# A change to a kernel

A Trainium2 kernel in raw Bass. Each change is traced through the code before it is run; then its result is given, and at the end why.

## The inputs

From the reference program:

~~~python
kernel_name = 'mk_seq_postln_d1_jaxref_r8_02c4b4'
_drawn_inputs = setup_inputs
def setup_inputs(seed: int=0):
    np.random.seed(seed)
    _w = jnp.asarray
    def _L0_attn_setup():
        import jax, jax.numpy as jnp
        import numpy as np
        DIM = 128
        HEADS = 16
        DIM_HEAD = DIM // HEADS
        LATENT = DIM // 4
        SCALE = DIM_HEAD ** (-0.5)
        key = jax.random.key(seed)
        ks = jax.random.split(key, 8)
        B, S = (2, 256)
        init = lambda k, shape, fan_in: jax.random.normal(k, shape, jnp.float32) * fan_in ** (-0.5)
        return {'x': jax.random.normal(ks[0], (B, S, DIM), jnp.float32), 'Wq': init(ks[1], (DIM, DIM), DIM), 'bq': jnp.zeros((DIM,), jnp.float32), 'Wl': init(ks[2], (DIM, LATENT), DIM), 'bl': jnp.zeros((LATENT,), jnp.float32), 'Wk': init(ks[3], (LATENT, DIM), LATENT), 'bk': jnp.zeros((DIM,), jnp.float32), 'Wv': init(ks[4], (LATENT, DIM), LATENT), 'bv': jnp.zeros((DIM,), jnp.float32), 'Wo': init(ks[5], (DIM, DIM), DIM), 'bo': jnp.zeros((DIM,), jnp.float32)}
    _L0_attn_in = _L0_attn_setup()
    def _L0_ffn_setup():
        import jax, jax.numpy as jnp
        import numpy as np
        B, L, H, E, FF, C = (4, 256, 128, 8, 512, 2)
        key = jax.random.key(seed)
        ks = jax.random.split(key, 6)
        s = 0.02
        return {'x': jax.random.normal(ks[0], (B, L, H), dtype=jnp.float32), 'Wg': jax.random.normal(ks[1], (H, E), dtype=jnp.float32) * s, 'W1': jax.random.normal(ks[2], (E, H, FF), dtype=jnp.float32) * s, 'b1': jnp.zeros((E, FF), dtype=jnp.float32), 'W2': jax.random.normal(ks[3], (E, FF, H), dtype=jnp.float32) * s, 'b2': jnp.zeros((E, H), dtype=jnp.float32)}
    _L0_ffn_in = _L0_ffn_setup()
    _d = {'L0_attn_x': _L0_attn_in['x'], 'L0_attn_Wq': _L0_attn_in['Wq'], 'L0_attn_bq': _L0_attn_in['bq'], 'L0_attn_Wl': _L0_attn_in['Wl'], 'L0_attn_bl': _L0_attn_in['bl'], 'L0_attn_Wk': _L0_attn_in['Wk'], 'L0_attn_bk': _L0_attn_in['bk'], 'L0_attn_Wv': _L0_attn_in['Wv'], 'L0_attn_bv': _L0_attn_in['bv'], 'L0_attn_Wo': _L0_attn_in['Wo'], 'L0_attn_bo': _L0_attn_in['bo'], 'L0_ffn_Wg': _L0_ffn_in['Wg'], 'L0_ffn_W1': _L0_ffn_in['W1'], 'L0_ffn_b1': _L0_ffn_in['b1'], 'L0_ffn_W2': _L0_ffn_in['W2'], 'L0_ffn_b2': _L0_ffn_in['b2']}
    _x0 = _d['L0_attn_x']
    _d['L0_attn_x'] = jax.random.normal(jax.random.fold_in(jax.random.key(seed), 1), (16, 256, 128), dtype=_x0.dtype)
    del _x0
    return _d
def setup_inputs(seed=0):
    import zlib
    import numpy as np
    out = dict(_drawn_inputs(seed))
    spreads = {'L0_attn_bq': (0.0, 0.436),
     'L0_attn_bl': (0.0, 0.1),
     'L0_attn_bk': (0.0, 0.8),
     'L0_attn_bv': (0.0, 0.1),
     'L0_attn_bo': (0.0, 0.1),
     'L0_ffn_b1': (0.0, 0.427),
     'L0_ffn_b2': (0.0, 0.1)}
    factors = {}
    for name, (base, spread) in spreads.items():
        noise = np.random.default_rng([zlib.crc32(name.encode()), seed]).standard_normal(out[name].shape)
        drawn = base * np.exp(spread * noise) if base else spread * noise
        out[name] = jnp.asarray(drawn.astype(out[name].dtype))
    for name, factor in factors.items():
        out[name] = (out[name] * factor).astype(out[name].dtype)
    return out
~~~

## The kernel

This version passes the check below. Parts that the changes do not touch are left out, as marked.

~~~python
from contextlib import ExitStack
import concourse.bass as bass
from concourse import mybir
P = 128
ALU = mybir.AluOpType
ACT = mybir.ActivationFunctionType
AX = mybir.AxisListType.X
F32 = mybir.dt.float32
F32R = mybir.dt.float32r
BF16 = mybir.dt.bfloat16
F16 = mybir.dt.float16
I32 = mybir.dt.int32
U32 = mybir.dt.uint32
BATCHES, SEQ, D = 16, 256, 128
HEADS, DH, LATENT = 16, 8, 32
EXPERTS, FF = 8, 512
TOKENS = BATCHES * SEQ
CAPACITY = TOKENS * 2 // EXPERTS
TILES = TOKENS // P
PAIRS = BATCHES // 2
NPART = TILES * EXPERTS
SCALE = DH ** -0.5
EPS = 1e-5
NR = NG = 4
# ... lines 25 to 31 stand in the diff
HOT_PARTS = [TILES // tiles for tiles in HOT_TILES]
EARLY_TURN = (1, 6)
BLOCKS = [[(0, 2)], [(2, 4), (6, 2)]]
TURN_CHUNK = 3
ID_BASE = TOKENS // 2
LAG = 12
T_COLS, LANES = 4, 4
# ... lines 39 to 52 stand in the diff
        at.setdefault(step, []).append((job, 0))
# ... lines 54 to 60 stand in the diff
    for n in range(1, PAIRS):
        for job, step in PREP_STEP.items():
            at.setdefault(32 * (n - 1) + step, []).append((job, n))
        for side in range(2):
# ... lines 65 to 69 left out
        bank = BANK[job[0]]
# ... lines 71 to 75 left out
def due(step, offset):
    b, rest = divmod(step - offset, HEADS)
    return b if rest == 0 and 0 <= b < BATCHES else None
# ... lines 79 to 81 left out
    def next(self):
        self.value += 1
        return self.value
def passed(engine, waits):
    engine.sem_inc(waits, 1)
def post_ln_layer(nc, x, Wq, bq, Wl, bl, Wk, bk, Wv, bv, Wo, bo, Wg, W1, b1, W2, b2, out):
    with ExitStack() as ctx:
        def sb(name, shape, dt=F32):
            return ctx.enter_context(nc.sbuf_tensor(name, shape, dt))
        def psum(name, shape):
            return ctx.enter_context(nc.psum_tensor(name, shape, F32))
        def sem(name):
            return ctx.enter_context(nc.semaphore(name))
# ... lines 95 to 98 left out
        ps_second = banks[:, 5:7]
        ps_pv = banks[:, 7].rearrange("p (r i) -> p r i", r=2)
        ps_up, ps_turn = banks[:, 0:4], banks[:, 4]
        ps_a = ps_job[:, 0]
# ... lines 103 to 109 stand in the diff
        wlk, wlv = sb("wlk", [P, P]), sb("wlv", [P, GATED])
        wo, wg, woT = sb("wo", [P, GATED]), sb("wg", [P, EXPERTS]), sb("woT", [P, P])
        bl_col, bias_in_cols, bias_cols = sb("bl_col", [LATENT, 1]), sb("bias_in_cols", [P, 4]), sb("bias_cols", [P, 2])
# ... lines 113 to 115 left out
        b1_rows, b1_cols = sb("b1_rows", [EXPERTS * FBLK, P]), sb("b1_cols", [P, EXPERTS * FBLK])
        b2_all = sb("b2_all", [P, EXPERTS, D])
        rows = sb("rows", [P, TILES, GATED])
        xT = sb("xT", [P, 2 * SEQ])
        kq_full = sb("kq_full", [P, 2, 2 * SEQ])
        k_full, q_full = kq_full[:, 0], kq_full[:, 1]
        k_hi, k_lo = sb("k_hi", [P, 2 * SEQ], F32R), sb("k_lo", [P, 2 * SEQ], F32R)
# ... lines 123 to 127 left out
        k_pad = sb("k_pad", [P, 2, LANES, T_COLS, 2 * SEQ], F32R)
# ... lines 129 to 134 left out
        o_nat, oT = sb("o_nat", [P, 2, D]), sb("oT", [P, SEQ])
        stats, mv_all = sb("stats", [P, 2, 6]), sb("mv_all", [P, TILES, 2])
        var_eps, rstd = sb("var_eps", [P, 2]), sb("rstd", [P, TILES])
        neg_lg, inverse = sb("neg_lg", [P, 2 * EXPERTS]), sb("inverse", [P, 2 * EXPERTS])
        k_flat = k_pad[:, 0].rearrange("p c t j -> p (c t j)")
        wq_in, wl_in, kv_in, bias_in, out_in, late_in = (
            sem(name) for name in ("wq_in", "wl_in", "kv_in", "bias_in", "out_in", "late_in"))
        x_in = [sem(f"x_in{i}") for i in range(2)]
        ident_made, consts_set, zeroed = sem("ident_made"), sem("consts_set"), sem("zeroed")
        centring_made, gate_made, gate_kept = sem("centring_made"), sem("gate_made"), sem("gate_kept")
        keys_zeroed = [[sem(f"keys_zeroed{i}{c}") for c in range(LANES)] for i in range(2)]
# ... lines 146 to 150 left out
        wlT_copied, wlk_copied, wlv_copied, biases_copied = (
            sem(name) for name in ("wlT_copied", "wlk_copied", "wlv_copied", "biases_copied"))
# ... lines 153 to 161 stand in the diff
        stack_k_in = [[sem(f"stack_k_in{i}{c}") for c in range(LANES)] for i in range(2)]
        shift_in = [sem(f"shift_in{c}") for c in range(LANES)]
        first_full, first_free = sem("first_full"), sem("first_free")
# ... lines 165 to 167 left out
        pool_waits, act_waits = sem("pool_waits"), sem("act_waits")
        indices_set, linked_step = sem("indices_set"), sem("linked_step")
        y_added, var_made, rstd_made, rows_made, lg_made = (
            sem(name) for name in ("y_added", "var_made", "rstd_made", "rows_made", "lg_made"))
        neg_made, powered, plus_made, gates_made, rows_stored = (
# ... lines 173 to 180 stand in the diff
        above, n_above = sb("above", [P, 3]), sb("n_above", [P, 1])
        lo_hi, bounds = sb("lo_hi", [P, 2, EXPERTS]), sb("bounds", [P, 2, EXPERTS])
        hi_col = sb("hi_col", [P, 1])
        part_i, col_i = sb("part_i", [P, 2], I32), sb("col_i", [P, 2, P], I32)
        part_f = sb("part_f", [P, 2])
# ... lines 186 to 197 stand in the diff
        token_i, token_id = sb("token_i", [P, TILES], I32), sb("token_id", [P, TILES])
        def by_group(flat):
# ... lines 200 to 209 left out
        w1_buf = sb("w1_buf", [P, 2, FF])
# ... lines 211 to 214 left out
        w1_hi, w1_lo = (k_flat[:, 1024 * i:1024 * (i + 1)].rearrange("p (s f) -> p s f", s=2)
                        for i in range(2))
# ... lines 217 to 221 left out
        tensor_step, vector_step = sem("tensor_step"), sem("vector_step")
# ... lines 223 to 225 left out
        w1_in, w2_in = ([sem(f"{name}{i}") for i in range(2)] for name in ("w1_in", "w2_in"))
        w1_hi_made, w1_cut, taken_hi_made = sem("w1_hi_made"), sem("w1_cut"), sem("taken_hi_made")
# ... lines 228 to 246 left out
        def copied_out(engine, job):
            engine.wait_ge(job_free[BANK[job[0]]], NUMBER[job] + 1)
# ... lines 249 to 253 left out
        def q_rows(term):
            return slice(32 * term, 32 * term + 32)
        def k_rows(term, c):
# ... lines 257 to 271 stand in the diff
                sp.dma_start(rows[:, 4 * pair:4 * pair + 4, 0:D], x_tiled[:, 4 * pair:4 * pair + 4]
                             ).then_inc(x_in[pair % 2], 16)
            load_x(0)
            sp.dma_start(wq_nat[:], Wq).then_inc(wq_in, 16)
            for i, row in enumerate((bq, bk)):
                for half in range(2):
# ... lines 278 to 284 stand in the diff
                for term in (0, 1):
                    sp.dma_start(q_stack[q_rows(term), 0, side].bitcast(F32), q_hi[:, cols].bitcast(F32)
                                 ).then_inc(first_q_in[side], 16)
                sp.wait_ge(first_q_cut, side + 1)
                sp.dma_start(q_stack[q_rows(2), 0, side].bitcast(F32), q_lo[:, cols].bitcast(F32)
                             ).then_inc(first_q_in[side], 16)
# ... lines 291 to 303 stand in the diff
                sp.dma_start(q_stack[ROWS_1 + c:ROWS_1 + c + 1, b // 2 % 2, b % 2].bitcast(F32),
                             shift_t[:, c].bitcast(F32)).then_inc(shift_in[c], 16)
            def stack_q(pair, side):
                if pair > 1:
                    sp.wait_ge(second_full, 32 * (pair - 1))
# ... lines 309 to 330 left out
            for g in range(LANES * BATCHES):
                pair, ago = divmod(g, 2 * LANES)
# ... lines 333 to 340 stand in the diff
                    elif ago >= 4:
# ... lines 342 to 380 left out
        def _(pool):
# ... lines 382 to 386 left out
            def zero_keys(i, c):
                for t in range(T_COLS):
                    ins = g.memset(k_pad[:, i, c, t].bitcast(F32), 0.0)
                ins.then_inc(keys_zeroed[i][c], 1)
            for c in (1, 3):
                zero_keys(0, c)
# ... lines 393 to 401 stand in the diff
                for side in range(2):
                    for j in range(2):
                        ins = g.memset(v_ones[:, i, side, j], 0.0)
            ins.then_inc(zeroed, 1)
# ... lines 406 to 440 left out
            def split(pair, job, full, hi, lo_, rounded, cut):
                copied_out(pool, (job, pair))
                if job == "q":
                    for sem_in in first_q_in if pair == 1 else stack_q_in[(pair - 1) % 2]:
# ... lines 445 to 451 stand in the diff
                pool.wait_ge(rounded, pair)
                g.tensor_tensor(lo_[:], full, hi[:].bitcast(F32), ALU.subtract).then_inc(cut, 1)
            def normalise_rows(b):
                these = rows[:, 2 * b:2 * b + 2, D:GATED]
# ... lines 456 to 464 left out
                g.tensor_scalar(neg_lg[:], lg[:, 2 * b:2 * b + 2].rearrange("p t e -> p (t e)"), -1.0, 80.0,
                                ALU.mult, ALU.min).then_inc(neg_made, 1)
                for i in range(2):
                    tile = 2 * b + i
# ... lines 469 to 478 stand in the diff
            g.iota(col_i[:, 0], pattern=[[0, 16], [1, EXPERTS]], base=0, channel_multiplier=0).then_inc(indices_set, 1)
            g.iota(col_i[:, 1], pattern=[[1, 16], [0, EXPERTS]], base=0, channel_multiplier=0).then_inc(indices_set, 1)
            g.iota(iota32_i[:], pattern=[[1, 32]], base=0, channel_multiplier=0).then_inc(indices_set, 1)
            g.iota(token_i[:], pattern=[[P, TILES]], base=-ID_BASE, channel_multiplier=1).then_inc(indices_set, 1)
            g.memset(ones_b[:], 1.0).then_inc(indices_set, 1)
# ... lines 484 to 490 stand in the diff
                if pair > 1:
                    normalise_rows(2 * pair - 4)
                copy_v(pair)
                if pair > 1:
# ... lines 495 to 500 stand in the diff
                ids = token_id[:, ts].unsqueeze(2).unsqueeze(3).to_broadcast([P, HOT_TILES[0], GROUPS[0][1], 32])
                g.tensor_tensor(hot_b[0][:, ts], hot_b[0][:, ts], ids, ALU.mult).then_inc(hot_id_made[0], 1)
            pool.wait_ge(found, 1)
            pool.wait_ge(rows_stored, 32 * BATCHES)
# ... lines 505 to 547 left out
        def _(act):
            s = nc.scalar
# ... lines 550 to 559 stand in the diff
                for half in range(2):
                    ins = s.copy(out.rearrange("p (s u d t) -> p s u d t", s=2, u=2, t=T_COLS)[:, half],
                                 nat.rearrange("p (s t u d) -> p s u d t", s=2, t=T_COLS, u=2)[:, half])
                ins.then_inc(done, 1)
# ... lines 564 to 566 left out
            s.copy(xT[:, 0:SEQ], ps_first[:, 0, 0:SEQ]).then_inc(xT_copied[0], 1)
            act.wait_ge(kv_in, 48)
            permute(wkv[:, 0], wk_nat[:], wk_turned)
            def first_hi(side, full, hi, bank, col, done):
# ... lines 571 to 586 stand in the diff
                if kind not in ("max", "woT", "xT", "q", "k", "v", "oT"):
# ... lines 588 to 641 left out
            for part in range(HOT_PARTS[1]):
                act.wait_ge(hot_b_made, HOT_PARTS[0] + part + 1)
                for t in range(part * HOT_TILES[1], (part + 1) * HOT_TILES[1]):
# ... lines 645 to 651 stand in the diff
                    if f == 0 and not (type(n) is int and blk < 2):
                        act.wait_ge(down_full, 4 * n + blk - 1)
                    passed(act, act_waits)
# ... lines 655 to 680 left out
        def _(pe):
# ... lines 682 to 711 left out
            def run_job(job):
# ... lines 713 to 719 left out
                elif kind == "woT":
                    mm = t_.transpose(bank[:, 0:P], wo[:, 0:D], ident)
                elif kind == "wowg":
                    copied_out(pe, ("woT", 0))
                    mm = t_.matmul(bank[:, 0:EXPERTS], woT[:], ident_gate[:, D:GATED], start=True, stop=True)
                elif kind == "bo":
# ... lines 726 to 731 stand in the diff
                        mm = t_.transpose(bank[:, a * P:(a + 1) * P], rows[:, 4 * i + a, 0:D], ident)
                elif kind in ("q", "k"):
                    copied_out(pe, ("xT", i))
                    mm = t_.matmul(bank, wq[:] if kind == "q" else wlk[:], xT[:], start=True, stop=True)
# ... lines 736 to 761 left out
            def first_pass(h):
                b, k = divmod(h, HEADS)
                c, t = divmod(k, T_COLS)
                n, side = divmod(b, 2)
# ... lines 766 to 773 stand in the diff
                    if t == 0 and side == 0:
                        pe.wait_ge(stack_k_in[n % 2][c], loads_before(n))
# ... lines 776 to 820 left out
            for step in range(LAST_STEP + 1):
# ... lines 822 to 825 left out
                if 0 <= step - LAG < STEPS:
                    second_pass(step - LAG)
                for j in range(2):
# ... lines 829 to 846 stand in the diff
            pe.wait_ge(vector_step, stepped.next())
# ... lines 848 to 871 stand in the diff
                if not (type(n) is int and n == 0 and blk == 0):
                    pe.wait_ge(turned_copied, 4 * n + blk)
                for c in range(4):
                    mm = t_.transpose(ps_turn[:, c * P:(c + 1) * P], taken[:, side, 4 * hb + c, 0:D], ident)
# ... lines 876 to 948 left out
        def _(dve):
            v = nc.vector
            for c in (0, 2):
                for t in range(T_COLS):
                    ins = v.memset(k_pad[:, 0, c, t].bitcast(F32), 0.0)
                ins.then_inc(keys_zeroed[0][c], 1)
            dve.wait_ge(wl_turned, 1)
            v.tensor_copy(wlT[:], ps_job[0:LATENT, 1, 0:P]).then_inc(wlT_copied, 1)
            dve.wait_ge(x_turned, 2)
# ... lines 958 to 964 stand in the diff
            def first_lo(side, bank, hi, lo_, hi_made, col, done):
                cols = slice(side * SEQ, (side + 1) * SEQ)
                dve.wait_ge(hi_made, side + 1)
                v.scalar_tensor_tensor(out=lo_[:, cols], in0=bank[:, 0:SEQ], scalar=col, in1=hi[:, cols].bitcast(F32),
                                       op0=ALU.add, op1=ALU.subtract).then_inc(done, 1)
# ... lines 970 to 977 stand in the diff
            v.tensor_copy(wlv[:, D:GATED], ps_pv[:, 1, 0:EXPERTS])
            v.tensor_copy(ident_gate[:, D:GATED], ps_pv[:, 1, 0:EXPERTS]).then_inc(gate_kept, 1)
            v.memset(index[:, EXPERTS:], 0)
            def take_maxima(h):
# ... lines 982 to 986 left out
                v.tensor_reduce(row_max[:, c, 2 * t:2 * t + 2], ps_first[:, h % 3].rearrange("p (i j) -> p i j", i=2),
                                AX, ALU.max).then_inc(first_free, 1)
            def normalised(bank):
                return bank.rearrange("p (g m) -> p g m", m=32)[:, :, 0:2 * (DH + 1)].rearrange(
                    "p g (u m) -> p g u m", u=2)
# ... lines 992 to 1001 stand in the diff
                elif kind == "norm":
                    v.reciprocal(den[:], normalised(bank)[:, :, :, DH]).then_inc(den_done, 1)
# ... lines 1004 to 1016 left out
            def take_stats(b):
                copied_out(dve, ("y", b))
                for i in range(2):
                    v.bn_stats(stats[:, i], rows[:, 2 * b + i, 0:D]).then_inc(stats_done, 1)
            def average(b):
# ... lines 1022 to 1027 stand in the diff
                    n = step - 16
                    for j in range(4):
# ... lines 1030 to 1046 left out
                elif step == 39:
                    dve.wait_ge(linked_step, linked.next())
                    v.tensor_copy(same_eb[:], same_e[:]).then_inc(linked_step, 1)
                elif step == 40:
                    dve.wait_ge(linked_step, linked.next())
                    v.scalar_tensor_tensor(out=before_b[:], in0=col_i[:, 1], scalar=part_f[:, 1:2], in1=same_e[:],
# ... lines 1053 to 1058 stand in the diff
                if step < STEPS:
                    take_maxima(step)
                if due(step, TAIL_STEP["norm"]) is not None:
                    scale_o(due(step, TAIL_STEP["norm"]))
                if due(step, STATS_STEP) is not None:
# ... lines 1064 to 1104 stand in the diff
                dve.wait_ge(linked_step, linked.next())
                v.scalar_tensor_tensor(out=thr[:], in0=widths[:, n, 1:2].to_broadcast([P, 4]), scalar=n_above[:, 0:1],
                                       in1=next_thr[:], op0=ALU.mult, op1=ALU.add).then_inc(linked_step, 1)
                dve.wait_ge(linked_step, linked.next())
# ... lines 1109 to 1112 left out
            dve.wait_ge(linked_step, linked.next())
            v.tensor_scalar(lo_hi[:, 1], ident[:, 0:EXPERTS], hi_col[:, 0:1], None, ALU.mult).then_inc(vector_step, 1)
            dve.wait_ge(vector_step, sent.next())
            dve.wait_ge(tensor_step, read.next())
# ... lines 1117 to 1154 stand in the diff
                v.tensor_scalar(slot_a[group][:], these, 5, None, ALU.arith_shift_right).then_inc(linked_step, 1)
                dve.wait_ge(linked_step, linked.next())
                v.tensor_scalar(slot_b[group][:], these, 31, None, ALU.bitwise_and).then_inc(linked_step, 1)
                dve.wait_ge(linked_step, linked.next())
# ... lines 1159 to 1242 left out
            def two_experts(n, begin, last=False):
                for blk in range(4):
                    if not begin or blk > 1:
                        copy_turned(n, blk)
                    if blk > 1:
                        add_up(n, blk - 2)
# ... lines 1249 to 1254 stand in the diff
            two_experts(0, True)
            with dve.Fori(1, EXPERTS // 2 - 1) as n:
# ... lines 1257 to 1273 left out
def kernel(**inputs):
# ... lines 1275 to 1280 left out
    for name in _INS:
        a = _np.ascontiguousarray(inputs[name])
        arrays[f"in_{name}"] = a
        args.append(nc.dram_tensor(f"in_{name}", a.shape, _mybir.dt.from_np(a.dtype), kind="ExternalInput").ap())
# ... lines 1285 to 1287 left out
~~~

## The check

Each version is built for the chip and then run in the instruction-level simulator with its race detector on. The run must end, and the outputs must be finite and agree with the reference within bounds. A version can fail by a data race, a semaphore race, a deadlock, NaN or inf, wrong values, a read of memory that it has not written, or a refusal by the build. The simulator fills memory that was never written with NaN and refuses most reads of bytes that still belong to an earlier tile.

## Change 1, to the kernel above

~~~diff
--- before.py
+++ after.py
@@ -25,7 +25,7 @@
 TERMS = 3
 GATED = D + EXPERTS
 CHUNKS = CAPACITY // P
-SEARCH_STEPS = 12
+SEARCH_STEPS = 13
 FBLK = FF // P
 GROUPS = [(0, 2), (2, 6)]
 HOT_TILES = [16, 4]
@@ -39,14 +39,15 @@
 STEPS = BATCHES * HEADS
 ROWS_1 = TERMS * 32
 K_TERMS, Q_TERMS = ("hi", "lo", "hi"), ("hi", "hi", "lo")
-BANK = {"max": 0, "woT": 0, "wowg": 0, "bo": 0, "xT": 1, "q": 1, "k": 1, "v": 1, "norm": 1, "oT": 1, "y": 1}
-ONCE_STEP = {"woT": 3, "wowg": 7, "bo": 11}
+BANK = {"max": 0, "woT": 0, "wowg": 0, "bo": 0, "bound": 1, "b1": 1, "xT": 1, "q": 1, "k": 1, "v": 1, "norm": 1, "oT": 1, "y": 1}
+ONCE_STEP = {"woT": 3, "wowg": 7, "bo": 11, "bound": 60, "b1": 220}
 PREP_STEP = {"xT": 4, "q": 10, "k": 12}
 V_STEP = (14, 16)
 TAIL_STEP = {"norm": 34, "oT": 38, "y": 40}
 STATS_STEP, AVERAGE_STEP = 42, 43
-PV_STEP, O_STEP, POWER_STEP = (LAG + 4, LAG + 6), 31, 56
+PV_STEP, O_STEP, POWER_STEP, GATE_STEP = (LAG + 5, LAG + 7), 32, 56, 62
 LAST_STEP = (BATCHES - 1) * HEADS + AVERAGE_STEP
+LATE_GATES = {1: BATCHES - 2, 4: BATCHES - 1}
 def schedule():
     at = {}
     for job, step in ONCE_STEP.items():
@@ -54,7 +55,7 @@
     for side in range(2):
         at.setdefault(2 * side, []).append(("v", side))
     for g in range(LANES * BATCHES):
-        at.setdefault(4 * g + 5, []).append(("max", g))
+        at.setdefault(4 * g + 6, []).append(("max", g))
     for b in range(BATCHES):
         for job, step in TAIL_STEP.items():
             at.setdefault(16 * b + step, []).append((job, b))
@@ -103,7 +104,7 @@
         ident_gate, ones = sb("ident_gate", [P, GATED]), sb("ones", [P, P])
         ident, centring = ident_gate[:, 0:P], sb("centring", [P, P])
         warm = sb("warm", [P, 1])
-        eps_pair, minus_half, minus_one = (sb(name, [P, 2 * EXPERTS]) for name in ("eps_pair", "minus_half", "minus_one"))
+        eps_pair, minus_half = (sb(name, [P, 2 * EXPERTS]) for name in ("eps_pair", "minus_half"))
         wq_nat, wq = sb("wq_nat", [P, P]), sb("wq", [P, P])
         wl, wlT = sb("wl", [P, LATENT]), sb("wlT", [LATENT, P])
         wk_nat, wkv = sb("wk_nat", [LATENT, P]), sb("wkv", [LATENT, 2, P])
@@ -153,9 +154,10 @@
         first_q, first_k, first_q_hi, first_k_hi, first_q_cut, first_k_cut = (
             sem(name) for name in ("first_q", "first_k", "first_q_hi", "first_k_hi", "first_q_cut", "first_k_cut"))
         first_q_in = [sem(f"first_q_in{side}") for side in range(2)]
-        first_k_in = [[sem(f"first_k_in{side}{c}") for c in range(LANES)] for side in range(2)]
+        first_k_in = [[sem(f"first_k_in{c}{side}") if c == 0 or side else None for side in range(2)] for c in range(LANES)]
+        bias_out_in = sem("bias_out_in")
         job_full, job_free = [sem(f"job_full{i}") for i in range(2)], [sem(f"job_free{i}") for i in range(2)]
-        b1_out = sem("b1_out")
+        squared, norm_inverted, bound_made = sem("squared"), sem("norm_inverted"), sem("bound_made")
         rows_biased, logits_biased = sem("rows_biased"), sem("logits_biased")
         q_rounded, k_rounded, q_cut, k_cut = sem("q_rounded"), sem("k_rounded"), sem("q_cut"), sem("k_cut")
         stack_q_in = [[sem(f"stack_q_in{i}{side}") for side in range(2)] for i in range(2)]
@@ -173,8 +175,8 @@
             sem(name) for name in ("neg_made", "powered", "plus_made", "gates_made", "rows_stored"))
         lg = sb("lg", [P, TILES, EXPERTS])
         lgT = sb("lgT", [P, 2 * P])
-        abs_col, abs_row, bound = sb("abs_col", [P, 1]), sb("abs_row", [1, 1]), sb("bound", [1, 1])
-        bound_col = sb("bound_col", [P, 1])
+        gate_square, norm_col = sb("gate_square", [P, P]), sb("norm_col", [P, 1])
+        inverse_norm, bound_col = sb("inverse_norm", [P, 1]), sb("bound_col", [P, 1])
         quarters, widths = sb("quarters", [P, SEARCH_STEPS + 1, 4]), sb("widths", [P, SEARCH_STEPS + 1, 4])
         thr, next_thr = sb("thr", [P, 4]), sb("next_thr", [P, 4])
         counts = sb("counts", [P, 3], BF16)
@@ -186,12 +188,10 @@
         same_e, same_eb = sb("same_e", [P, P]), sb("same_eb", [P, P], BF16)
         before_b = sb("before_b", [P, P], BF16)
         upper_b, ones_b = sb("upper_b", [P, P], BF16), sb("ones_b", [P, P], BF16)
-        gt, ge = sb("gt", [P, TILES, EXPERTS], BF16), sb("ge", [P, TILES, EXPERTS], BF16)
-        tie, sel = sb("tie", [P, TILES, EXPERTS], BF16), sb("sel", [P, TILES, EXPERTS], BF16)
-        gt_sum, gt_all = sb("gt_sum", [P, EXPERTS], BF16), sb("gt_all", [P, EXPERTS])
-        tile_sum = sb("tile_sum", [P, 2, 2], BF16)
-        rank = sb("rank", [P, TILES, EXPERTS])
-        off_slot, slot = sb("off_slot", [P, NPART]), sb("slot", [P, NPART], I32)
+        masks, ge = sb("masks", [P, 2, TILES, EXPERTS], BF16), sb("ge", [P, TILES, EXPERTS], BF16)
+        gt, tie = masks[:, 0], masks[:, 1]
+        tile_sum = sb("tile_sum", [P, 4], BF16)
+        off_slot, slot = sb("off_slot", [P, 2, NPART]), sb("slot", [P, NPART], I32)
         slot_a, slot_b = ([sb(f"{name}{g}", [P, TILES, n], I32) for g, (_, n) in enumerate(GROUPS)]
                           for name in ("slot_a", "slot_b"))
         iota32_i, iota32 = sb("iota32_i", [P, 32], I32), sb("iota32", [P, 32])
@@ -257,15 +257,13 @@
             return slice(32 * term + DH * c, 32 * term + DH * c + DH)
         def loads_before(pair):
             return 16 * TERMS * ((pair + 1) // 2)
-        def first_lane(queue, side, c):
-            cols, lane = slice(side * SEQ, (side + 1) * SEQ), slice(32 * c, 32 * c + 32)
-            queue.wait_ge(first_k_hi, side + 1)
-            for term in (0, 2):
-                queue.dma_start(k_pad[k_rows(term, c), 0, c, :, cols].bitcast(F32), k_hi[lane, cols].bitcast(F32)
-                                ).then_inc(first_k_in[side][c], 16)
-            queue.wait_ge(first_k_cut, side + 1)
-            queue.dma_start(k_pad[k_rows(1, c), 0, c, :, cols].bitcast(F32), k_lo[lane, cols].bitcast(F32)
-                            ).then_inc(first_k_in[side][c], 16)
+        def first_lane(queue, side, c, terms=(0, 2, 1)):
+            cols, lane = slice(0 if c else side * SEQ, (side + 1) * SEQ), slice(32 * c, 32 * c + 32)
+            for term in terms:
+                queue.wait_ge(first_k_cut if term == 1 else first_k_hi, side + 1)
+                queue.dma_start(k_pad[k_rows(term, c), 0, c, :, cols].bitcast(F32),
+                                (k_lo if term == 1 else k_hi)[lane, cols].bitcast(F32)
+                                ).then_inc(first_k_in[c][side], 16)
         @block.sync
         def _(sp):
             def load_x(pair):
@@ -278,7 +276,10 @@
                     sp.dma_start(bias_in_cols[64 * half:64 * half + 64, i:i + 1],
                                  row[64 * half:64 * half + 64].rearrange("(t u d) -> u d t", t=T_COLS, u=2).unsqueeze(3), allow_slow_non_contiguous=True
                                  ).then_inc(bias_in, 16)
-            load_x(1)
+            sp.dma_start(wg[:], Wg).then_inc(out_in, 16)
+            for i, row in ((2, bv), (3, bo)):
+                sp.dma_start(bias_in_cols[:, i:i + 1], row.unsqueeze(1)).then_inc(bias_out_in, 16)
+            sp.dma_start(wo[:, 0:D], Wo).then_inc(out_in, 16)
             def first_q_rows(side):
                 cols = slice(side * SEQ, (side + 1) * SEQ)
                 sp.wait_ge(first_q_hi, side + 1)
@@ -291,13 +292,15 @@
             def load_minus(i, c):
                 sp.dma_start(k_pad[ROWS_1 + c:ROWS_1 + c + 1, i, c].bitcast(F32), minus[:]).then_inc(minus_in[i][c], 16)
             first_q_rows(0)
-            for c in (1, 3):
-                sp.wait_ge(keys_zeroed[0][c], 1)
-                first_lane(sp, 0, c)
+            sp.wait_ge(keys_zeroed[0][0], 1)
+            first_lane(sp, 0, 0, (2, 1))
+            load_x(1)
             sp.wait_ge(minus_made, 1)
             for c in range(LANES):
                 sp.wait_ge(keys_zeroed[0][c], 1)
                 load_minus(0, c)
+            for c in (1, 3):
+                first_lane(sp, 1, c)
             def load_shift(g):
                 b, c = divmod(g, LANES)
                 copied_out(sp, ("max", g))
@@ -333,8 +336,8 @@
                 load_shift(g)
                 if g == 0:
                     first_q_rows(1)
-                elif g <= LANES:
-                    first_lane(sp, 1, g - 1)
+                elif g == 1:
+                    first_lane(sp, 1, 0)
                 if pair + 1 < PAIRS:
                     if ago == 3:
                         stack_q(pair + 1, 0)
@@ -393,9 +396,8 @@
             g.memset(minus[:], -1.0).then_inc(minus_made, 1)
             g.memset(ones[:], 1.0)
             g.memset(eps_pair[:], EPS)
-            g.memset(minus_half[:], -0.5)
-            g.memset(minus_one[:], -1.0).then_inc(consts_set, 1)
-            pool.wait_ge(first_full, 1)
+            g.memset(minus_half[:], -0.5).then_inc(consts_set, 1)
+            g.tensor_scalar(centring[:], ident, 1.0 / D, None, ALU.subtract).then_inc(centring_made, 1)
             for c in range(LANES):
                 zero_keys(1, c)
             for i in range(2):
@@ -445,7 +447,7 @@
                         pool.wait_ge(sem_in, loads_before(max(pair - 1, 1)))
                 else:
                     for c in range(LANES):
-                        for sem_in in [first_k_in[i][c] for i in range(2)] if pair == 1 else [stack_k_in[(pair - 1) % 2][c]]:
+                        for sem_in in first_k_in[c][1 if c else 0:] if pair == 1 else [stack_k_in[(pair - 1) % 2][c]]:
                             pool.wait_ge(sem_in, loads_before(max(pair - 1, 1)))
                 passed(pool, pool_waits)
                 g.tensor_copy(hi[:], full).then_inc(rounded, 1)
@@ -469,10 +471,9 @@
                     g.tensor_scalar(rows[:, tile, 0:D], rows[:, tile, 0:D], mv_all[:, tile, 0:1], rstd[:, tile:tile + 1],
                                     ALU.subtract, ALU.mult).then_inc(rows_made, 1)
                 pool.wait_ge(powered, b + 1)
+                if b:
+                    pool.wait_ge(gates_made, b)
                 g.tensor_scalar(inverse[:], neg_lg[:], 1.0, None, ALU.add).then_inc(plus_made, 1)
-                pool.wait_ge(plus_made, b + 1)
-                g.tensor_tensor(these, inverse[:].rearrange("p (t e) -> p t e", t=2),
-                                minus_one[:].rearrange("p (t e) -> p t e", t=2), ALU.pow).then_inc(gates_made, 1)
             copy_v(0)
             add_bo(0)
             g.iota(part_i[:], pattern=[[0, 2]], base=0, channel_multiplier=1).then_inc(indices_set, 1)
@@ -484,7 +485,14 @@
             pool.wait_ge(indices_set, 6)
             g.affine_select(out=upper_b[:], in_=ones_b[:], compare_op=ALU.is_gt, fill=0.0, base=0,
                             pattern=[[1, P]], channel_multiplier=-1).then_inc(indices_set, 1)
+            def take_bound():
+                copied_out(pool, ("bound", 0))
+                g.tensor_tensor(inverse_norm[:], norm_col[:], minus_half[:, 0:1], ALU.pow).then_inc(norm_inverted, 1)
+                pool.wait_ge(norm_inverted, 1)
+                g.tensor_tensor(bound_col[:], norm_col[:], inverse_norm[:], ALU.mult).then_inc(bound_made, 1)
             for pair in range(1, PAIRS):
+                if pair == 3:
+                    take_bound()
                 add_bo(pair)
                 split(pair, "q", q_full, q_hi, q_lo, q_rounded, q_cut)
                 split(pair, "k", k_full, k_hi, k_lo, k_rounded, k_cut)
@@ -495,6 +503,10 @@
                     normalise_rows(2 * pair - 3)
             for b in range(BATCHES - 4, BATCHES):
                 normalise_rows(b)
+            pool.wait_ge(w1_in[0], 16)
+            pool.wait_ge(w1_hi_made, 1)
+            passed(pool, pool_waits)
+            g.tensor_tensor(w1_lo[:, 0], w1_buf[:, 0], w1_hi[:, 0].bitcast(F32), ALU.subtract).then_inc(w1_cut, 1)
             for part in range(HOT_PARTS[0]):
                 ts = slice(part * HOT_TILES[0], (part + 1) * HOT_TILES[0])
                 pool.wait_ge(hot_b_made, part + 1)
@@ -550,10 +562,6 @@
             act.dma_start(wl[:], Wl).then_inc(wl_in, 16)
             for dst, src in ((wk_nat[:], Wk), (wkv[:, 1], Wv), (bl_col[:], bl.unsqueeze(1))):
                 act.dma_start(dst, src).then_inc(kv_in, 16)
-            act.dma_start(wg[:], Wg).then_inc(out_in, 16)
-            for i, row in ((2, bv), (3, bo)):
-                act.dma_start(bias_in_cols[:, i:i + 1], row.unsqueeze(1)).then_inc(bias_in, 16)
-            act.dma_start(wo[:, 0:D], Wo).then_inc(out_in, 16)
             act.wait_ge(ident_made, 1)
             s.activation(warm[:], ident[:, 0:1], ACT.Exp).then_inc(warmed, 1)
             def permute(out, nat, done):
@@ -571,16 +579,16 @@
                 act.wait_ge(full, side + 1)
                 s.activation(hi[:, side * SEQ:(side + 1) * SEQ], bank[:, 0:SEQ], ACT.Identity,
                              bias=col).then_inc(done, 1)
-            act.wait_ge(bias_in, 96)
+            act.wait_ge(bias_in, 64)
             first_hi(0, first_q, q_hi, ps_first[:, 1], bq_col, first_q_hi)
             act.wait_ge(biases_copied, 1)
             first_hi(0, first_k, k_hi, ps_first[:, 2], bk_col, first_k_hi)
             act.wait_ge(keys_zeroed[0][0], 1)
-            first_lane(act, 0, 0)
+            first_lane(act, 0, 0, (0,))
             first_hi(1, first_q, q_hi, ps_second[:, 0], bq_col, first_q_hi)
             first_hi(1, first_k, k_hi, ps_second[:, 1], bk_col, first_k_hi)
             act.wait_ge(keys_zeroed[0][2], 1)
-            first_lane(act, 0, 2)
+            first_lane(act, 1, 2)
             def evacuate(job):
                 kind, i = job
                 bank = ps_job[:, BANK[kind]]
@@ -645,7 +653,7 @@
                     flat = hot_b[1][:, t].rearrange("p e s -> p (e s)")
                     ins = s.activation(flat, flat, ACT.Copy, scale=token_id[:, t:t + 1])
                 ins.then_inc(hot_id_made[1], 1)
-            act.wait_ge(b1_out, 1)
+            copied_out(act, ("b1", 0))
             def gelu(n, blk):
                 for f in range(FBLK):
                     act.wait_ge(up_full, 16 * n + 4 * blk + f + 1)
@@ -726,6 +734,12 @@
                     copied_out(pe, ("wowg", 0))
                     t_.matmul(bank[:, 0:GATED], bv_col.to_broadcast([P, P]), wo[:], start=True, stop=False)
                     mm = t_.matmul(bank[:, 0:GATED], bo_col.to_broadcast([P, P]), ident_gate[:], start=False, stop=True)
+                elif kind == "bound":
+                    pe.wait_ge(squared, 1)
+                    mm = t_.matmul(bank[:, 0:1], gate_square[:], ones[:, 0:1], start=True, stop=True)
+                elif kind == "b1":
+                    pe.wait_ge(late_in, 32)
+                    mm = t_.transpose(bank[:, 0:EXPERTS * FBLK], b1_rows[:], ident[0:EXPERTS * FBLK, 0:EXPERTS * FBLK])
                 elif kind == "xT":
                     pe.wait_ge(x_in[i % 2], 16 * (i // 2 + 1))
                     for a in range(4):
@@ -766,8 +780,8 @@
                 if n == 0:
                     if k == 0:
                         pe.wait_ge(first_q_in[side], 16 * TERMS)
-                    if t == 0:
-                        pe.wait_ge(first_k_in[side][c], 16 * TERMS)
+                    if t == 0 and (side == 0 or c == 0):
+                        pe.wait_ge(first_k_in[c][0 if side == 0 and c == 0 else 1], 16 * TERMS)
                 else:
                     if k == 0:
                         pe.wait_ge(stack_q_in[n % 2][side], loads_before(n))
@@ -829,18 +843,11 @@
                     if step >= PV_STEP[j] and (step - PV_STEP[j]) % 4 == 0 and (step - PV_STEP[j]) // 4 < LANES * BATCHES:
                         pv((step - PV_STEP[j]) // 4, j)
             stepped = Count()
-            pe.wait_ge(late_in, 32)
-            t_.transpose(ps_second[:, 0, 0:EXPERTS * FBLK], b1_rows[:],
-                         ident[0:EXPERTS * FBLK, 0:EXPERTS * FBLK]).then_inc(tensor_step, 1)
             pe.wait_ge(lg_made, BATCHES)
             for i in range(2):
                 mm = t_.transpose(ps_a[:, i * P:(i + 1) * P], lg[:, 16 * i:16 * i + 16].rearrange("p t e -> p (t e)"),
                                   ident)
             mm.then_inc(tensor_step, 1)
-            pe.wait_ge(vector_step, stepped.next())
-            t_.transpose(ps_pv[0:1, 0, 0:P], abs_col[:], ident).then_inc(tensor_step, 1)
-            pe.wait_ge(vector_step, stepped.next())
-            t_.matmul(ps_a[:, 0:1], ones[0:1, :], bound[:], start=True, stop=True).then_inc(tensor_step, 1)
             for n in range(SEARCH_STEPS):
                 pe.wait_ge(counted, 3 * n + 3)
                 t_.matmul(ps_pv[:, 0, 0:3], same_eb[:], counts[:], start=True, stop=True).then_inc(totalled, 1)
@@ -848,24 +855,20 @@
             t_.matmul(ps_a[:, 0:2 * EXPERTS], ones[:], lo_hi[:].rearrange("p a e -> p (a e)"), start=True,
                       stop=True).then_inc(tensor_step, 1)
             pe.wait_ge(vector_step, stepped.next())
-            t_.matmul(ps_pv[:, 0, 0:EXPERTS], ones_b[:], gt_sum[:], start=True, stop=True).then_inc(tensor_step, 1)
-            def prefix(mask, which):
-                flat = mask[:].rearrange("p t e -> p (t e)")
-                for i in range(2):
-                    mm = t_.matmul(ps_pv[:, 1, i:i + 1], flat[:, i * P:(i + 1) * P], ones_b[:, 0:1], start=True, stop=True)
-                mm.then_inc(tensor_step, 1)
-                pe.wait_ge(vector_step, stepped.next())
-                t_.matmul(ps_a[:, 0:NPART], upper_b[:], flat, start=True, stop=False, skip_group_check=True)
-                first = tile_sum[:, which, 0:1].to_broadcast([P, P])
-                second = tile_sum[:, which, 1:2].to_broadcast([P, P])
-                t_.matmul(ps_a[:, 0:P], first, before_b[:], start=False, stop=False, skip_group_check=True)
-                t_.matmul(ps_a[:, P:2 * P], first, same_eb[:], start=False, stop=False, skip_group_check=True)
-                t_.matmul(ps_a[:, P:2 * P], second, before_b[:], start=False, stop=True,
-                          skip_group_check=True).then_inc(tensor_step, 1)
+            masks_flat = masks[:].rearrange("p w t e -> p (w t e)")
+            for i in range(4):
+                mm = t_.matmul(ps_pv[:, 1, i:i + 1], masks_flat[:, i * P:(i + 1) * P], ones_b[:, 0:1], start=True, stop=True)
+            mm.then_inc(tensor_step, 1)
             pe.wait_ge(vector_step, stepped.next())
-            prefix(tie, 0)
-            pe.wait_ge(vector_step, stepped.next())
-            prefix(sel, 1)
+            t_.matmul(ps_a, upper_b[:], masks_flat, start=True, stop=False, skip_group_check=True)
+            SUMS = {0: [(0, before_b)], 1: [(0, same_eb), (1, before_b)],
+                    2: [(0, same_eb), (1, same_eb), (2, before_b)],
+                    3: [(0, same_eb), (1, same_eb), (2, same_eb), (3, before_b)]}
+            for half, terms in SUMS.items():
+                for i, ends in terms:
+                    mm = t_.matmul(ps_a[:, half * P:(half + 1) * P], tile_sum[:, i:i + 1].to_broadcast([P, P]), ends[:],
+                                   start=False, stop=(half == 3 and i == 3), skip_group_check=True)
+            mm.then_inc(tensor_step, 1)
             def turn(n, blk):
                 side, hb = divmod(blk, 2)
                 pe.wait_ge(taken_in[blk], 64 * (n + 1))
@@ -958,7 +961,8 @@
             v.tensor_copy(xT[:, SEQ:], ps_job[:, 0, 0:SEQ]).then_inc(xT_copied[1], 1)
             dve.wait_ge(weights_made, 1)
             v.tensor_copy(wlk[:], ps_job[:, 1, 0:P]).then_inc(wlk_copied, 1)
-            dve.wait_ge(bias_in, 96)
+            dve.wait_ge(bias_in, 64)
+            dve.wait_ge(bias_out_in, 32)
             dve.wait_ge(biases_made, 1)
             v.tensor_tensor(bias_cols[:], ps_pv[:, 0, 0:2], bias_in_cols[:, 1:3], ALU.add).then_inc(biases_copied, 1)
             dve.wait_ge(biases_copied, 1)
@@ -970,8 +974,6 @@
             first_lo(0, ps_first[:, 1], q_hi, q_lo, first_q_hi, bq_col, first_q_cut)
             first_lo(0, ps_first[:, 2], k_hi, k_lo, first_k_hi, bk_col, first_k_cut)
             v.tensor_copy(wlv[:, 0:D], ps_job[:, 1, P:2 * P]).then_inc(wlv_copied, 1)
-            dve.wait_ge(ident_made, 1)
-            v.tensor_scalar(centring[:], ident, 1.0 / D, None, ALU.subtract).then_inc(centring_made, 1)
             first_lo(1, ps_second[:, 0], q_hi, q_lo, first_q_hi, bq_col, first_q_cut)
             first_lo(1, ps_second[:, 1], k_hi, k_lo, first_k_hi, bk_col, first_k_cut)
             dve.wait_ge(gate_made, 1)
@@ -992,10 +994,14 @@
             def evacuate(job):
                 kind, b = job
                 bank = ps_job[:, BANK[kind]]
-                if kind not in ("wowg", "bo", "norm", "y"):
+                if kind not in ("wowg", "bo", "bound", "b1", "norm", "y"):
                     return
                 made(dve, job)
-                if kind == "wowg":
+                if kind == "bound":
+                    ins = v.tensor_scalar(norm_col[:], bank[:, 0:1], 1.002 * D, 2.0 ** -100, ALU.mult, ALU.max)
+                elif kind == "b1":
+                    ins = v.tensor_copy(b1_cols[:], bank[:, 0:EXPERTS * FBLK])
+                elif kind == "wowg":
                     ins = v.tensor_copy(wo[:, D:GATED], bank[:, 0:EXPERTS])
                 elif kind == "bo":
                     ins = v.tensor_copy(bo_all[:], bank[:, 0:GATED])
@@ -1022,6 +1028,10 @@
                 dve.wait_ge(stats_done, 2 * b + 2)
                 for i in range(2):
                     v.bn_aggr(mv_all[:, 2 * b + i], stats[:, i]).then_inc(mv_done, 1)
+            def gate_rows(b):
+                dve.wait_ge(plus_made, b + 1)
+                v.reciprocal(rows[:, 2 * b:2 * b + 2, D:GATED], inverse[:].rearrange("p (t e) -> p t e", t=2)
+                             ).then_inc(gates_made, 1)
             sent, linked = Count(), Count()
             def routing_constant(step):
                 if 16 <= step < 16 + SEARCH_STEPS + 1:
@@ -1053,6 +1063,24 @@
                                            op0=ALU.is_gt, op1=ALU.mult).then_inc(linked_step, 1)
                 elif step == 41:
                     dve.wait_ge(linked_step, linked.next())
+                    spread = ident_gate[:, D:GATED].unsqueeze(1).to_broadcast([P, P // EXPERTS, EXPERTS])
+                    v.tensor_tensor(gate_square[:].rearrange("p (t e) -> p t e", e=EXPERTS), spread, spread, ALU.mult
+                                    ).then_inc(squared, 1)
+                elif step == 90:
+                    dve.wait_ge(bound_made, 1)
+                    v.tensor_scalar(bound_col[:].bitcast(I32), bound_col[:].bitcast(I32), 0x7F800000, None,
+                                    ALU.bitwise_and).then_inc(linked_step, 1)
+                elif step == 92:
+                    dve.wait_ge(linked_step, linked.next())
+                    v.tensor_scalar(bound_col[:], bound_col[:], 2.0, None, ALU.mult).then_inc(linked_step, 1)
+                elif step == 94:
+                    dve.wait_ge(linked_step, linked.next())
+                    v.tensor_scalar(widths[:], quarters[:], bound_col[:, 0:1], None, ALU.mult).then_inc(linked_step, 1)
+                elif step == 96:
+                    dve.wait_ge(linked_step, linked.next())
+                    v.tensor_scalar(thr[:], widths[:, 0], bound_col[:, 0:1], None, ALU.subtract).then_inc(linked_step, 1)
+                elif step == 98:
+                    dve.wait_ge(linked_step, linked.next())
             for step in range(LAST_STEP + 1):
                 for job in JOBS_AT.get(step, ()):
                     evacuate(job)
@@ -1064,41 +1092,25 @@
                     take_stats(due(step, STATS_STEP))
                 if due(step, AVERAGE_STEP) is not None:
                     average(due(step, AVERAGE_STEP))
+                if due(step, GATE_STEP) is not None:
+                    gate_rows(due(step, GATE_STEP))
                 routing_constant(step)
             def cut_w1(n, side):
                 dve.wait_ge(w1_in[side], 16 * (n + 1))
                 dve.wait_ge(w1_hi_made, 2 * n + side + 1)
                 v.tensor_tensor(w1_lo[:, side], w1_buf[:, side], w1_hi[:, side].bitcast(F32),
                                 ALU.subtract).then_inc(w1_cut, 1)
-            cut_w1(0, 0)
             read = Count()
             dve.wait_ge(tensor_step, read.next())
-            v.tensor_copy(b1_cols[:], ps_second[:, 0, 0:EXPERTS * FBLK]).then_inc(b1_out, 1)
-            dve.wait_ge(tensor_step, read.next())
             v.tensor_copy(lgT[:], ps_a[:, 0:2 * P]).then_inc(linked_step, 1)
-            dve.wait_ge(linked_step, linked.next())
-            v.tensor_reduce(abs_col[:], lgT[:], AX, ALU.max, apply_absolute_value=True).then_inc(vector_step, 1)
-            dve.wait_ge(vector_step, sent.next())
-            dve.wait_ge(tensor_step, read.next())
-            v.tensor_reduce(abs_row[:], ps_pv[0:1, 0, 0:P], AX, ALU.max).then_inc(linked_step, 1)
-            dve.wait_ge(linked_step, linked.next())
-            v.tensor_scalar(bound[:].bitcast(I32), abs_row[:].bitcast(I32), 0x7F800000, None,
-                            ALU.bitwise_and).then_inc(linked_step, 1)
-            dve.wait_ge(linked_step, linked.next())
-            v.tensor_scalar(bound[:], bound[:], 2.0, 2.0 ** -100, ALU.mult, ALU.max).then_inc(vector_step, 1)
-            dve.wait_ge(vector_step, sent.next())
-            dve.wait_ge(tensor_step, read.next())
-            v.tensor_copy(bound_col[:], ps_a[:, 0:1]).then_inc(linked_step, 1)
-            dve.wait_ge(linked_step, linked.next())
-            v.tensor_scalar(widths[:], quarters[:], bound_col[:, 0:1], None, ALU.mult).then_inc(linked_step, 1)
-            dve.wait_ge(linked_step, linked.next())
-            v.tensor_scalar(thr[:], widths[:, 0], bound_col[:, 0:1], None, ALU.subtract).then_inc(linked_step, 1)
             dve.wait_ge(linked_step, linked.next())
             for n in range(SEARCH_STEPS):
                 for j in range(3):
                     v.tensor_scalar(hits[:, j], lgT[:], thr[:, j + 1:j + 2], None, ALU.is_ge, ALU.add,
                                     accum_out=counts[:, j:j + 1]).then_inc(counted, 1)
                 v.tensor_scalar(next_thr[:], widths[:, n + 1], thr[:, 0:1], None, ALU.add)
+                if n in LATE_GATES:
+                    gate_rows(LATE_GATES[n])
                 dve.wait_ge(totalled, n + 1)
                 v.tensor_scalar(above[:], ps_pv[:, 0, 0:3], CAPACITY - 0.5, None, ALU.is_ge, ALU.add,
                                 accum_out=n_above[:]).then_inc(linked_step, 1)
@@ -1117,38 +1129,23 @@
             v.tensor_copy(bounds[:].rearrange("p a e -> p (a e)"), ps_a[:, 0:2 * EXPERTS]).then_inc(linked_step, 1)
             dve.wait_ge(linked_step, linked.next())
             wide = [P, TILES, EXPERTS]
-            v.tensor_tensor(gt[:], lg[:], bounds[:, 1].unsqueeze(1).to_broadcast(wide), ALU.is_ge).then_inc(linked_step, 1)
+            v.tensor_tensor(gt, lg[:], bounds[:, 1].unsqueeze(1).to_broadcast(wide), ALU.is_ge).then_inc(linked_step, 1)
             dve.wait_ge(linked_step, linked.next())
-            with nc.allow_low_precision("counts up to 32 are exact in bfloat16"):
-                v.tensor_reduce(gt_sum[:], gt[:].rearrange("p t e -> p e t"), AX, ALU.add).then_inc(vector_step, 1)
-                dve.wait_ge(vector_step, sent.next())
             v.tensor_tensor(ge[:], lg[:], bounds[:, 0].unsqueeze(1).to_broadcast(wide), ALU.is_ge).then_inc(linked_step, 1)
             dve.wait_ge(linked_step, linked.next())
-            dve.wait_ge(tensor_step, read.next())
-            v.tensor_copy(gt_all[:], ps_pv[:, 0, 0:EXPERTS]).then_inc(linked_step, 1)
-            dve.wait_ge(linked_step, linked.next())
-            v.tensor_tensor(tie[:], ge[:], gt[:], ALU.subtract).then_inc(vector_step, 1)
+            v.tensor_tensor(tie, ge[:], gt, ALU.subtract).then_inc(vector_step, 1)
             dve.wait_ge(vector_step, sent.next())
             dve.wait_ge(tensor_step, read.next())
-            v.tensor_copy(tile_sum[:, 0], ps_pv[:, 1, 0:2]).then_inc(vector_step, 1)
+            v.tensor_copy(tile_sum[:], ps_pv[:, 1, 0:4]).then_inc(vector_step, 1)
             dve.wait_ge(vector_step, sent.next())
             dve.wait_ge(tensor_step, read.next())
-            ranks = ps_a[:, 0:NPART].rearrange("p (t e) -> p t e", e=EXPERTS)
-            v.tensor_tensor(rank[:], ranks, gt_all[:].unsqueeze(1).to_broadcast(wide), ALU.add).then_inc(linked_step, 1)
-            dve.wait_ge(linked_step, linked.next())
-            v.scalar_tensor_tensor(out=ge[:], in0=rank[:], scalar=CAPACITY - 0.5, in1=tie[:],
-                                   op0=ALU.is_lt, op1=ALU.mult).then_inc(linked_step, 1)
-            dve.wait_ge(linked_step, linked.next())
-            v.tensor_tensor(sel[:], gt[:], ge[:], ALU.add).then_inc(vector_step, 1)
-            dve.wait_ge(vector_step, sent.next())
-            v.tensor_scalar(off_slot[:], sel[:].rearrange("p t e -> p (t e)"), float(TOKENS), -float(TOKENS),
-                            ALU.mult, ALU.add).then_inc(linked_step, 1)
-            dve.wait_ge(linked_step, linked.next())
-            dve.wait_ge(tensor_step, read.next())
-            v.tensor_copy(tile_sum[:, 1], ps_pv[:, 1, 0:2]).then_inc(vector_step, 1)
-            dve.wait_ge(vector_step, sent.next())
-            dve.wait_ge(tensor_step, read.next())
-            v.tensor_tensor(slot[:], ps_a[:, 0:NPART], off_slot[:], ALU.add).then_inc(linked_step, 1)
+            for which in range(2):
+                v.scalar_tensor_tensor(out=off_slot[:, which], in0=ps_a[:, which * NPART:(which + 1) * NPART],
+                                       scalar=-float(TOKENS), in1=masks[:, which].rearrange("p t e -> p (t e)"),
+                                       op0=ALU.add, op1=ALU.mult).then_inc(linked_step, 1)
+                dve.wait_ge(linked_step, linked.next())
+            v.scalar_tensor_tensor(out=slot[:], in0=off_slot[:, 0], scalar=float(TOKENS), in1=off_slot[:, 1],
+                                   op0=ALU.add, op1=ALU.add).then_inc(linked_step, 1)
             dve.wait_ge(linked_step, linked.next())
             for group, (first, n) in enumerate(GROUPS):
                 these = slot[:].rearrange("p (t e) -> p t e", e=EXPERTS)[:, :, first:first + n]
@@ -1249,6 +1246,8 @@
                     elif not begin:
                         add_up(n - 1, blk + 2)
                     if blk == 1:
+                        if begin:
+                            dve.wait_ge(w1_cut, 1)
                         cut_w1(n, 1)
                     elif blk == 3 and not last:
                         cut_w1(n + 1, 0)
~~~

### Trace

1. Inventory, in diff order.
- `SEARCH_STEPS` 12→13. `BANK` and `ONCE_STEP` gain "bound" (bank 1, step 60) and "b1" (bank 1, step 220). PV, O and max move one step later. `GATE_STEP` and `LATE_GATES` are new.
- `minus_one` is dropped. `first_k_in` is re-indexed [c][side]. `bias_out_in`, `squared`, `norm_inverted` and `bound_made` are added, and `b1_out` is dropped.
- `gate_square`, `norm_col`, `inverse_norm`, `masks`, a four-column `tile_sum` and a two-plane `off_slot` replace older buffers.
- `first_lane` takes terms. Sync takes the wg, bv, bo and wo loads, and `load_x(1)` moves later.
- Pool makes `centring` and the first `w1_lo`, and adds `take_bound`. It loses the `first_full` wait and the gate pow.
- ACT waits for bias_in 64. PE gets two jobs and a merged prefix. DVE gets `gate_rows`, bound steps 90 to 98 and a shorter routing tail.

2. Schedule. Steps mod 16 of the tail jobs are 2, 6 and 8; prep jobs mod 32 are 4, 10, 12, 14 and 16. Step 60 is 12 mod 16 and 28 mod 32, and so is step 220, so neither collides. The last max is 4·63+6 = 258, and the last PV is 4·63+19 = 271, below LAST_STEP 283. Batch 0's last PV is at 31, before norm at 34.

3. Key loads. Lane 0, side 0 gets term 0 from ACT and terms 2 and 1 from sync: 48 on `first_k_in[0][0]`. Lanes 1 to 3 use side 1 with columns 0:512 after `first_k_hi` and `first_k_cut` reach 2, giving 48 on `first_k_in[c][1]`. PE picks index 0 only for side 0, c 0; Pool's slice `[1 if c else 0:]` matches. Could sync block PE at step 4? `load_x(1)` follows waits up to the first k cut, and lanes 1 and 3 go out before `load_shift(0)`. Lane 0, side 1 goes out at g 1, after max 1 at step 10, before PE step 16. No cycle there.

4. Biases. bq and bk in two halves each give 64, and bv and bo give 32 on `bias_out_in`. DVE waits for both before reading columns 1:3. The PE "bo" job follows `copied_out(pe, ("wowg", 0))`, which DVE releases after those waits. Any other bias_in wait lies in lines left out.

5. `centring` on Pool. The new line is `g.tensor_scalar(centring[:], ident, 1.0 / D, None, ALU.subtract)`. It reads `ident`. The removed DVE copy stood behind `dve.wait_ge(ident_made, 1)`. What orders the Pool read? The Pool lines in front are `zero_keys(0, c)` for 1 and 3, then memsets of `minus`, `ones`, `eps_pair` and `minus_half`; none is a wait. The old `pool.wait_ge(first_full, 1)` is gone too, and it stood after that point in any case.

6. Who writes `ident`? DVE's and ACT's openings do not; ACT waits for `ident_made`. The writer would be in Pool's five unprinted lines 382 to 386, which must also hold the making of the identity. Whether a self-wait follows it there is not printed; the old program had no Pool reader needing one. Elsewhere Pool self-dependencies are waited: `pool.wait_ge(rounded, pair)`, `pool.wait_ge(indices_set, 6)`, `pool.wait_ge(norm_inverted, 1)`. The Trainium skill's GPSIMD page says consecutive Pool instructions are no barrier between cores, and asks for a semaphore where another core's partitions are read. This read is per partition, so each core reads its own rows; how the detector treats that case the skill does not say. The suspicion stays open, and it is the only access found without a printed ordering.

7. Bound. `gate_square` is made at DVE step 41 and signalled by `squared`; PE waits for it at step 60. Column sums of squares times 1.002·128 give norm², its root bounds |lg|, and masking the exponent then doubling gives a power of two above it. With weights near 0.02 that is about 2.56→4. The final bin is 8/4^13 = 2^-23, no coarser than before. Pool's `take_bound` comes at pair 3, after `normalise_rows(1)` near step 72; DVE waits at step 90. No cycle. `quarters` has 14 rows, filled at steps 16 to 29; an unprinted `elif` for step 29 cannot be excluded.

8. Gates. Batch b is due at 62+16b: b 13 at 270, b 14 at 286, past 283. `LATE_GATES` covers 14 and 15 at search trips 1 and 4. Pool waits for `gates_made` b before rewriting `inverse`, and DVE waits for `plus_made` b+1. For b 1, Pool needs DVE step 62 and ACT step 72, and DVE reads at 78. Closed.

9. `w1_lo` side 0. Pool waits for w1_in 16 and w1_hi_made 1, then increments `w1_cut`. DVE's `dve.wait_ge(w1_cut, 1)` precedes its own increment, so the order is fixed.

10. Routing tail. vector_step counts 1 (lo_hi), 2 (tie), 3 (tile_sum); PE waits for three. tensor_step counts 1 to 4; DVE reads four. `masks_flat` is 512 columns, one bank. Column sums ≤128 are exact in bf16. `SUMS` places ties after all gt elements of the expert. An unselected entry gives 4096, and a tie past capacity gives at least 1024, whose shift by 5 is 32, outside 0..31. Each selected entry keeps a unique slot. Each DVE operation has one PSUM input.

11. b1. PE waits late_in 32 at step 220, and ACT waits via `copied_out`. Where late_in is loaded is left out; a load after the g loop would matter, but it is not printed.

12. Weighing. Arithmetic, counts and waits close in the printed code. The one access that lost its printed ordering is Pool's read of `ident` for `centring`, so a data race is the likeliest failure, met early. An unprinted self-wait, or a detector that accepts Pool's order, would let the version pass.

Verdict before the run: it fails with a data race (chance of passing: 43 in 100).

### Result

The version failed with a data race.

~~~text
RaceCondition: Single-core race (core 0)
READ(ident_gate) without proper synchronization with prior op WRITE(ident_gate) which is Pool instruction #7, but this READ is only synchronized with Pool instructions through #5.
Prior Instruction I-558 :  PL TensorScalarAffineSelect out=[dt.float32@ident_gate_set:[[136, 128], [1, 128]]] in=[R[Pool_val_1065353216_559], dt.float32@ident_gate_set:[[136, 128], [1, 128]]] base=0 pattern=[[-1, 128]] channel_multiplier=1 compare_op=AluOpType.not_equal fill_value=nan  update:S[ident_made]++1
Current Instruction I-573 :  PL TensorScalarPtr out=[dt.float32@centring_set:[[128, 128], [1, 128]]] in=[dt.float32@ident_gate_set:[[136, 128], [1, 128]], 0.0078125] op0=AluOpType.subtract reverse0=False op1=AluOpType.bypass reverse1=False apply_transpose=False is_tensor_scalar_addr=False is_scalar_tensor_tensor=False is_tensor_tensor_scan=False negate_second_output=False  update:S[centring_made]++1
~~~

## Trying a fix

Steps 5 and 6 of the trace found this fault. The READ is I-573, the `centring` line moved to Pool; the prior WRITE is Pool instruction #7, I-558, which increments `ident_made`. Pool is synchronized only through #5, so it must wait for `ident_made` 1 before that line.

~~~diff
--- before.py
+++ after.py
@@ -398,4 +398,5 @@
             g.memset(eps_pair[:], EPS)
             g.memset(minus_half[:], -0.5).then_inc(consts_set, 1)
+            pool.wait_ge(ident_made, 1)
             g.tensor_scalar(centring[:], ident, 1.0 / D, None, ALU.subtract).then_inc(centring_made, 1)
             for c in range(LANES):
~~~

The wait counts the completion of I-558, the very write the message names, and that instruction stands earlier in Pool's own program, so it cannot deadlock. No count changes, since `ident_made` is only waited on. The remaining risk is a second fault hidden behind this early one: the reordered loads, the new bound job, the late gates or the merged prefix. The trace closed those in printed code, though left-out lines may still hold a surprise. Chance of passing: 72 in 100.

The patched version passed the check.

The run confirms that waiting for `ident_made` before the `centring` line clears the race and that no second fault stops the check; the patched version was not run on a chip. The patch cures the fault by ordering the read after the completion of the write, and keeps the move to Pool. It gives up only Pool starting this read before that completion. Leaving the line on DVE behind its old `dve.wait_ge(ident_made, 1)` would also order the read, but would take back the move. The passing run does not test each other hunk alone.

## Why change 1 failed

The rule that decides the case comes from the message: the checker does not count program order on Pool, so a Pool read of an operand that Pool wrote still needs a wait that covers that write, or an explicit drain. In the kernel above the reader of `ident` for `centring` was DVE, behind `dve.wait_ge(ident_made, 1)`. The change removed that wait together with the copy.

On a chip the harm is unclear (not run). Both operands start at the same partition and span 128, so each Q7 core reads the rows it wrote itself. The Trainium skill's GPSIMD page asks for a wait where a different core wrote the partitions, and says that completion does not hold back the next Pool instruction. By the printed code, at least twelve memsets also stand between the two: eight from `zero_keys(0, c)` for lanes 1 and 3, and the four of `minus`, `ones`, `eps_pair` and `minus_half`.

The trace in hindsight. The forecast was right, by the right cause. Steps 5 and 6 decided it, and they hold. The result settles step 6's two doubts: the writer is on Pool, with no self-wait that covers it, and the checker does not accept Pool's program order. Step 6 rested on left-out lines for the writer. The passing run of the patched version also clears the doubts of steps 7 and 11 over unprinted lines, in the simulator only.

To carry over. When an instruction moves to the engine that produced its operand, list the waits removed with the old copy and check that a wait which covers the producer's write, or an explicit drain, stands before the new one, since this checker does not count Pool's program order.
